# A change to a kernel

A Trainium2 kernel in raw Bass. Each change is traced through the code before it is run; then its result is given, and at the end why.

## The inputs

The reference program's inputs, by name, type and shape:

~~~text
x: float32 [32, 32, 128]
cond_64: float32 [32, 64]
L0_cond_wt: float32 [8, 128]
L0_cond_wg: float32 [8, 64]
L0_cond_w_gate: float32 [8, 128, 64]
L0_cond_w_up: float32 [8, 128, 64]
L0_cond_w_down: float32 [8, 64, 128]
L0_cond_sw_gate: float32 [128, 128]
L0_cond_sw_up: float32 [128, 128]
L0_cond_sw_down: float32 [128, 128]
L0_ffn_ln1_w: float32 [128]
L0_ffn_ln1_b: float32 [128]
L0_ffn_in_proj_w: float32 [384, 128]
L0_ffn_in_proj_b: float32 [384]
L0_ffn_out_proj_w: float32 [128, 128]
L0_ffn_out_proj_b: float32 [128]
L0_ffn_ln2_w: float32 [128]
L0_ffn_ln2_b: float32 [128]
L0_ffn_router_w: float32 [8, 128]
L0_ffn_w1: float32 [8, 128, 256]
L0_ffn_w2: float32 [8, 256, 128]
~~~

## The kernel

This version passes the check below. Parts that the changes do not touch are left out, as marked.

~~~python
from contextlib import ExitStack
import concourse.bass as bass
from concourse import mybir
F32 = mybir.dt.float32
F32R = mybir.dt.float32r
I32 = mybir.dt.int32
U32 = mybir.dt.uint32
ALU = mybir.AluOpType
ACT = mybir.ActivationFunctionType
AX_X = mybir.AxisListType.X
P = 128
HALVES = 2
BATCH = 32
SEQ = 32
D = 128
GROUPS = 4
GB = 4
N = GROUPS * P
NB = GROUPS * GB
E = 8
M = 64
CB = E * M // P + 1
ROUTED = CB - 1
SHARED = CB - 1
F = 256
FB = E * F // P
LAG = 3
LOW_TURN = 3
HEADS = 16
HD = D // HEADS
HG = 4
RT = HEADS // HG
EPS = 1e-5
LEAK = 0.01
MASKED = -1e30
RSQRT_SEED = 0x5F3759DF
HALLEY = 3 / 8
ROW_BQ, ROW_BK, ROW_BV, ROW_LN1W, ROW_LN1B, ROW_LN2W, ROW_LN2B = range(7)
ROW_WT, ROW_ROUTER, ROWS = 7, 15, 23
GROW_WG, GROWS = 32, 40
def build(nc, x, cond, wt, wg, w_gate, w_up, w_down, sw_gate, sw_up, sw_down, ln1_w, ln1_b, in_w, in_b,
          out_w, out_b, ln2_w, ln2_b, router_w, w1, w2, out):
    with ExitStack() as ctx:
        def sb(name, shape, dt=F32):
            return ctx.enter_context(nc.sbuf_tensor(name, shape, dt))
        def bank(name):
            return ctx.enter_context(nc.psum_tensor(name, [P, N], F32))
        def sem(name):
            return ctx.enter_context(nc.semaphore(name))
# ... lines 50 to 52 left out
        b_y = bank("b_y")
        b_s0 = bank("b_s0")
        b_s1 = bank("b_s1")
        b_t = bank("b_t")
        b_o = bank("b_o")
        b_s = [[b_s0, b_s1], [b_h0, b_h1]]
        b_tr = [b_t, b_w]
        b_ov = [b_o, b_y]
        b_h = [[b_s0, b_s1], [b_h1, b_s0, b_s1, b_h0]]
        b_we = [[b_t, b_h0], [b_w, b_t]]
        b_rt = [b_w, b_o, b_t, b_w]
        x_tok = sb("x_tok", [P, HALVES, GROUPS, D])
        rows = sb("rows", [ROWS, D])
# ... lines 66 to 73 left out
        wup_h, wup_l = sb("wup_h", [P, CB, P], F32R), sb("wup_l", [P, CB, P], F32R)
# ... lines 75 to 81 left out
        w2_h, w2_l = sb("w2_h", [P, FB, D], F32R), sb("w2_l", [P, FB, D], F32R)
        ident = sb("ident", [P, P])
        ident_r = sb("ident_r", [SEQ, GB, SEQ], F32R)
        causal = sb("causal", [SEQ, SEQ])
# ... lines 86 to 139 left out
        pool_const, pool_chain, pool_yb, pool_vx, pool_xo, pool_lo, pool_w1, pool_w2 = (
            sem(s) for s in ("pool_const", "pool_chain", "pool_yb", "pool_vx", "pool_xo",
                             "pool_lo", "pool_w1", "pool_w2"))
        act_cols, act_x, act_proj, act_g, act_gT, act_y, act_hT, act_qk, act_exp, act_pT = (
            sem(s) for s in ("act_cols", "act_x", "act_proj", "act_g", "act_gT", "act_y", "act_hT",
                             "act_qk", "act_exp", "act_pT"))
        act_aT, act_re, act_gel, act_yT, act_w1, act_w2, act_wh = (
            sem(s) for s in ("act_aT", "act_re", "act_gel", "act_yT", "act_w1", "act_w2", "act_wh"))
        dve_chain, dve_const, dve_xh, dve_x, dve_w, dve_gu, dve_split, dve_ld, dve_hn = (
            sem(s) for s in ("dve_chain", "dve_const", "dve_xh", "dve_x", "dve_w", "dve_gu", "dve_split",
                             "dve_ld", "dve_hn"))
        dve_hl, dve_kx, dve_dif, dve_att, dve_x1, dve_pm, dve_lo, dve_out, dve_qk = (
# ... lines 152 to 163 left out
        def low_done(k):
            mine = sum(i % FB % LOW_TURN == 0 for i in range(k + 1))
            return (dve_lo, mine) if k % FB % LOW_TURN == 0 else (pool_lo, k + 1 - mine)
        GT_SLOT = [0, 0, 1, 0]
        ORDER = [SHARED, 0, 1, 2, 3]
        block = ctx.enter_context(nc.Block())
        def tile_rows(ap, c, b):
            return ap.rearrange("s (c g b) h -> c b s g h", c=HALVES, g=GROUPS)[c, b]
        @block.sync
        def _(sp):
# ... lines 174 to 181 left out
            sp.dma_start(wdown[:, SHARED, :], sw_down).then_inc(ld_down, 16)
            for at, src in ((ROW_WT, wt), (ROW_BQ, in_b.rearrange("(k h) -> k h", k=3)), (ROW_LN1W, ln1_w.unsqueeze(0)),
                            (ROW_LN1B, ln1_b.unsqueeze(0)), (ROW_LN2W, ln2_w.unsqueeze(0)),
                            (ROW_LN2B, ln2_b.unsqueeze(0)), (ROW_ROUTER, router_w)):
                sp.dma_start(rows[at:at + src.shape[0], :], src).then_inc(ld_rows, 16)
            sp.dma_start(grows[0:GROW_WG, 0:M], cond).then_inc(ld_cond, 16)
# ... lines 188 to 202 left out
        def _(pool):
            chain = [0]
            def link(ins):
                chain[0] += 1
                ins.then_inc(pool_chain, 1)
                pool.wait_ge(pool_chain, chain[0])
            link(pool.memset(ident[:], 0.0))
            pool.affine_select(out=ident[:], in_=ident[:], compare_op=ALU.not_equal, fill=1.0, base=0,
                               pattern=[[-1, P]], channel_multiplier=1).then_inc(pool_const, 1)
            pool.memset(grows[:, M:D], 0.0).then_inc(pool_const, 1)
# ... lines 213 to 229 left out
            def residual_bias(c):
                pool.wait_ge(act_y, c + 1)
                if c == 0:
                    pool.wait_ge(ld_proj, 48)
                pool.wait_ge(act_hn, c + 1)
                pool.wait_ge(dve_hn, c + 1)
                pool.tensor_tensor(y_tok[:, c], y_tok[:, c], bo[:].unsqueeze(1).broadcast_to([P, GROUPS, D]),
                                   ALU.add).then_inc(pool_yb, 1)
            def spread_values(c, r):
                if r == 0:
                    pool.wait_ge(act_v, c + 1)
                if c:
                    pool.wait_ge(pe_pv, r + 1)
                pool.tensor_tensor(vx[:, :, r], vc[:, :, r].unsqueeze(2).broadcast_to([P, NB, HG, HD]),
                                   vmask[:].unsqueeze(1).broadcast_to([P, NB, HG, HD]),
                                   ALU.mult).then_inc(pool_vx, 1)
            def soft_sum(c, r):
# ... lines 247 to 259 left out
            def residual_in(c):
                pool.wait_ge(dve_x1, c + 1)
                pool.tensor_tensor(x_tok[:, c], x_tok[:, c], x1_tok[:, c], ALU.add).then_inc(pool_xo, 1)
            def ffn_low(c, i):
                k = FB * c + i
                if i % LOW_TURN == 0:
                    return
                pool.wait_ge(act_ph, k + 1)
                if k >= LAG:
                    pool.wait_ge(pe_y, k - LAG + 1)
                pool.tensor_tensor(p_l[:, k % LAG], pm[:, k % 2], p_h[:, k % LAG].bitcast(F32),
                                   ALU.subtract).then_inc(pool_lo, 1)
            def weight_low(which, i):
                full, high, low, src, dst = ((w1_s, w1_h, w1_l, act_w1, pool_w1), (w2_s, w2_h, w2_l, act_w2, pool_w2))[which]
                pool.wait_ge(src, i + 1)
                b = slice(4 * i, 4 * i + 4)
                pool.tensor_tensor(low[:, b], full[:, b], high[:, b].bitcast(F32), ALU.subtract).then_inc(dst, 1)
# ... lines 277 to 299 left out
        def _(act):
            act.dma_start(wgate[:, SHARED, :], sw_gate).then_inc(ld_shared, 16)
            act.dma_start(wup[:, SHARED, :], sw_up).then_inc(ld_shared, 16)
            def x_in(c):
                act.wait_ge(pe_x, c + 1)
                nc.scalar.copy(xT[:, c], b_s[0][c][:]).then_inc(act_x, 1)
            def gate_copy(c, n):
                k = CB * c + n
                act.wait_ge(pe_g, k + 1)
                if k >= 2:
                    act.wait_ge(dve_gu, k - 1)
                nc.scalar.copy(gate_s[:, k % 2], b_h0[:]).then_inc(act_g, 1)
            def norm_apply(j):
                slot, c = j // HALVES, j % HALVES
                act.wait_ge(dve_rs, j + 1)
                if c:
                    act.wait_ge(pe_hT, j)
                for g in range(GROUPS // 2):
                    ins = nc.scalar.activation(hn[:, slot, g], (y_tok, x1_tok)[slot][:, c, g], ACT.Identity,
                                               scale=lnw[:, 1, g:g + 1], bias=lnw[:, 3, g:g + 1])
                ins.then_inc(act_hn, 1)
            def route_exp(j, scale):
                act.wait_ge(dve_ld, j + 1)
                nc.scalar.activation(expo[:], rt[:, 0], ACT.Exp, scale=scale).then_inc(act_re, 1)
            def route_T(j):
                act.wait_ge(pe_gT, j + 1)
                nc.scalar.copy(gT[:, GT_SLOT[j]], b_rt[j][0:2 * E, :]).then_inc(act_gT, 1)
            def y_copy(c):
                act.wait_ge(pe_down, CB * (c + 1))
                nc.scalar.copy(y_tok[:, c].rearrange("p g h -> p (g h)"), b_y[:]).then_inc(act_y, 1)
            def norm_T(j):
                slot = j // HALVES
                w, b = ((ROW_LN1W, ROW_LN1B), (ROW_LN2W, ROW_LN2B))[slot]
                act.wait_ge(pe_hT, j + 1)
                if j == 1:
                    act.wait_ge(pe_k, 1)
                high = (hT_h[:], hT_h[:], h2_h[:, 0], h2_h[:, 1])[j]
                nc.scalar.activation(high, b_tr[j % HALVES][:], ACT.Identity, scale=cols[:, w:w + 1],
                                     bias=cols[:, b:b + 1]).then_inc(act_hh, 1)
                if j % HALVES:
                    act.wait_ge(dve_hl, j)
                    act.wait_ge(*((pe_v, 1) if slot == 0 else (pe_log, 3)))
                nc.scalar.activation(hT[:, slot], b_tr[j % HALVES][:], ACT.Identity, scale=cols[:, w:w + 1],
                                     bias=cols[:, b:b + 1]).then_inc(act_hT, 1)
            def q_copy(c):
                act.wait_ge(pe_q, c + 1)
                if c:
                    act.wait_ge(pe_s, RT * c)
                    act.wait_ge(dve_kx, c)
                nc.scalar.activation(qT[:], b_s[c][0][:], ACT.Identity, scale=1.0,
                                     bias=cols[:, ROW_BQ:ROW_BQ + 1])
            def k_copy(c):
                act.wait_ge(pe_k, c + 1)
                nc.scalar.activation(kT, b_s[c][1][:], ACT.Identity, scale=1.0,
                                     bias=cols[:, ROW_BK:ROW_BK + 1]).then_inc(act_k, 1)
            def k_spread(c):
                act.wait_ge(act_k, c + 1)
                for h in range(HG // 2):
                    ins = nc.scalar.mul(kx[:, h], kT, headmask[:, h:h + 1])
                ins.then_inc(act_qk, 1)
            def v_copy(c):
                act.wait_ge(pe_v, c + 1)
                if c:
                    act.wait_ge(pool_vx, RT * c)
                nc.scalar.copy(vc[:].rearrange("p b r d -> p (b r d)"), b_tr[c][:]).then_inc(act_v, 1)
            def soft_exp(c, r):
                act.wait_ge(dve_dif, RT * c + r + 1)
                nc.scalar.activation(prob[:, r], prob[:, r], ACT.Exp, scale=HD ** -0.5).then_inc(act_exp, 1)
            def prob_T(c, r):
                act.wait_ge(pe_pT, RT * c + r + 1)
                if c:
                    act.wait_ge(pe_pv, r + 1)
                nc.scalar.copy(probT[:, r], b_tr[c][:]).then_inc(act_pT, 1)
            def att_T(c):
                act.wait_ge(pe_aT, c + 1)
                if c:
                    act.wait_ge(pe_o, c)
                nc.scalar.activation(attT, b_s[c][0][:], ACT.Identity, scale=1.0,
                                     bias=cols[:, ROW_BV:ROW_BV + 1]).then_inc(act_aT, 1)
            def gelu(c, i):
                k = FB * c + i
                act.wait_ge(pe_h, k + 1)
                if k == 0:
                    act.wait_ge(pool_w1, FB // 4)
                if k >= 2:
                    act.wait_ge(dve_pm, k - 1)
                nc.scalar.activation(gel[:, k % 2], b_h[c][i % len(b_h[c])][:], ACT.Gelu).then_inc(act_gel, 1)
            def ffn_high(c, i):
                k = FB * c + i
                act.wait_ge(dve_pm, k + 1)
                if k >= LAG:
                    act.wait_ge(pe_y, k - LAG + 1)
                nc.scalar.copy(p_h[:, k % LAG], pm[:, k % 2]).then_inc(act_ph, 1)
            def y_out(c):
                act.wait_ge(pe_y, FB * (c + 1))
                if c:
                    act.wait_ge(pe_yT, c)
                nc.scalar.copy(yT[:], b_ov[c][:]).then_inc(act_yT, 1)
# ... lines 398 to 406 left out
            nc.scalar.copy(gcols[:], b_t[:, ROWS:ROWS + GROWS]).then_inc(act_cols, 1)
            nc.scalar.copy(cond4[:], b_t[:, ROWS:ROWS + GROW_WG].unsqueeze(1).broadcast_to([P, GB, SEQ])
                           ).then_inc(act_cols, 1)
            def w_high(which, i):
                high, full, ld, done = ((w1_h, w1_s, ld_w1, act_w1), (w2_h, w2_s, ld_w2, act_w2))[which]
                if i == 0:
                    act.wait_ge(ld, 16)
                nc.scalar.copy(high[:, 4 * i:4 * i + 4], full[:, 4 * i:4 * i + 4]).then_inc(done, 1)
# ... lines 415 to 420 left out
            act.wait_ge(pe_proj, 1)
            nc.scalar.copy(projT[:].rearrange("p k h -> p (k h)"), b_o[:]).then_inc(act_proj, 1)
            gate_copy(0, 2)
            route_T(0)
# ... lines 425 to 499 left out
        def _(dve):
            chain = [0]
            def link(ins):
                chain[0] += 1
                ins.then_inc(dve_chain, 1)
                dve.wait_ge(dve_chain, chain[0])
            def x_split(c):
                dve.wait_ge(act_x, c + 1)
                dve.tensor_copy(xT_h[:, c], xT[:, c]).then_inc(dve_xh, 1)
                dve.wait_ge(dve_xh, c + 1)
                dve.tensor_tensor(xT_l[:, c], xT[:, c], xT_h[:, c].bitcast(F32), ALU.subtract).then_inc(dve_x, 1)
            def w_low(i):
                full, high, low, b = ((wgate, wgate_h, wgate_l, slice(SHARED, CB)), (wup, wup_h, wup_l, slice(SHARED, CB)),
                                      (wgate, wgate_h, wgate_l, slice(0, SHARED)), (wup, wup_h, wup_l, slice(0, SHARED)))[i]
                dve.wait_ge(act_wh, i + 1)
                dve.tensor_tensor(low[:, b], full[:, b], high[:, b].bitcast(F32), ALU.subtract).then_inc(dve_w, 1)
            def wide(v):
                return v.unsqueeze(2).broadcast_to([P, GROUPS, E])
            def route_max(j):
                if j >= 1:
                    dve.wait_ge(act_re, j)
                dve.wait_ge(pe_log, j + 1)
                L = b_rt[j][:, 0:GROUPS * E].rearrange("p (g e) -> p g e", e=E)
                if j < HALVES:
                    if j == 0:
                        dve.wait_ge(act_lg, 1)
                    link(dve.tensor_tensor(logit[:], L, logit_g[:].unsqueeze(1).broadcast_to([P, GROUPS, E]), ALU.add))
                    L = logit[:]
                for g in range(GROUPS):
# ... lines 529 to 533 left out
                link(ins)
                ex = expert[:].unsqueeze(1).broadcast_to([P, GROUPS, E])
                for t in range(2):
                    ins = dve.tensor_tensor(rt[:, 1 + t], ex, wide(topi[:, :, t]), ALU.is_equal)
# ... lines 538 to 555 left out
            def gate_up(c, n):
                k = CB * c + n
                dve.wait_ge(act_g, k + 1)
                g = gate_s[:, k % 2]
                link(dve.scalar_tensor_tensor(leaky[:, k % 2], g, LEAK, g, ALU.mult, ALU.max))
                dve.wait_ge(pe_u, k + 1)
                if n == 2:
                    dve.wait_ge(pe_down, CB * c + 1)
                elif k > 2:
                    dve.wait_ge(dve_mid, k - 2 - (c and n > 2))
                dve.tensor_tensor(gu[:, k % 2], leaky[:, k % 2], b_h1[:], ALU.mult).then_inc(dve_gu, 1)
            def mids(c, n):
                k = ROUTED * c + n
                dve.wait_ge(dve_gu, CB * c + n + 2)
                dve.wait_ge(pe_wb, k + 1)
                if k >= 2:
                    dve.wait_ge(pe_down, CB * (c if n >= 2 else c - 1) + (n if n >= 2 else n + 4))
                dve.tensor_tensor(mid[:, n % 2], gu[:, (CB * c + n + 1) % 2], b_w[:], ALU.mult).then_inc(dve_mid, 1)
# ... lines 574 to 586 left out
            def norm_rsqrt(j):
                v, y, t, nb = (lnw[:, i] for i in range(4))
                link(dve.tensor_scalar(v, stat2[:, :, 1], EPS, None, ALU.add))
                link(dve.tensor_scalar(y.bitcast(I32), v.bitcast(I32), -0.5, float(RSQRT_SEED), ALU.mult, ALU.add))
                link(dve.tensor_tensor(t, y, y, ALU.mult))
                link(dve.tensor_tensor(t, t, v, ALU.mult))
                link(dve.scalar_tensor_tensor(nb, t, -10 / 3, t, ALU.add, ALU.mult))
                link(dve.scalar_tensor_tensor(y, nb, 5.0, y, ALU.add, ALU.mult))
                link(dve.tensor_tensor(t, y, y, ALU.mult))
                link(dve.scalar_tensor_tensor(t, t, -0.5 * HALLEY ** 3, v, ALU.mult, ALU.mult))
                link(dve.scalar_tensor_tensor(y, t, 1.5 * HALLEY, y, ALU.add, ALU.mult))
                dve.scalar_tensor_tensor(nb, stat2[:, :, 0], -1.0, y, ALU.mult, ALU.mult).then_inc(dve_rs, 1)
            def norm_apply(j):
                slot, c = j // HALVES, j % HALVES
                if c:
                    dve.wait_ge(pe_hT, j)
                for g in range(GROUPS // 2, GROUPS):
                    ins = dve.tensor_scalar(hn[:, slot, g], (y_tok, x1_tok)[slot][:, c, g], stat2[:, g, 0:1],
                                            lnw[:, 1, g:g + 1], ALU.subtract, ALU.mult)
                ins.then_inc(dve_hn, 1)
            def k_copy(c):
                dve.wait_ge(act_k, c + 1)
                if c:
                    dve.wait_ge(pe_s, RT * c)
                for h in range(HG // 2, HG):
                    ins = dve.tensor_scalar(kx[:, h], kT, headmask[:, h:h + 1], None, ALU.mult)
                ins.then_inc(dve_kx, 1)
            def norm_split(j):
                high, low = ((hT_h[:], hT_l[:]), (hT_h[:], hT_l[:]),
                             (h2_h[:, 0], h2_l[:, 0]), (h2_h[:, 1], h2_l[:, 1]))[j]
                dve.wait_ge(act_hT, j + 1)
                dve.tensor_tensor(low, hT[:, j // HALVES], high.bitcast(F32), ALU.subtract).then_inc(dve_hl, 1)
            def soft_max(c, r):
                dve.wait_ge(pe_s, RT * c + r + 1)
                s = b_s[c][r % 2][:].rearrange("p (q t) -> p q t", t=SEQ)
                link(dve.tensor_reduce(mx[:, r], s, AX_X, ALU.max))
                if c:
                    dve.wait_ge(pe_pT, RT * (c - 1) + r + 1)
                    if r < RT - 1:
                        dve.wait_ge(pool_sum, r + 1)
                dve.tensor_tensor(prob[:, r].rearrange("p (q t) -> p q t", t=SEQ), s,
                                  mx[:, r].unsqueeze(2).broadcast_to([P, GROUPS * HG, SEQ]),
                                  ALU.subtract).then_inc(dve_dif, 1)
            def last_sum(c):
                dve.wait_ge(act_exp, RT * (c + 1))
                dve.tensor_reduce(psum[:, :, RT - 1], prob[:, RT - 1].rearrange("p (g h t) -> p g h t", g=GROUPS, h=HG),
                                  AX_X, ALU.add).then_inc(dve_sum, 1)
            def attend(c):
                dve.wait_ge(pool_sum, (RT - 1) * (c + 1))
                dve.wait_ge(dve_sum, c + 1)
                link(dve.reciprocal(rsum[:], psum[:].rearrange("p g r h -> p (g r h)")))
                dve.wait_ge(pe_pv, RT * (c + 1))
                if c:
                    dve.wait_ge(pe_aT, c)
                dve.tensor_tensor(att.rearrange("p g (n d) -> p (g n) d", d=HD),
                                  b_ov[c][:].rearrange("p (q d) -> p q d", d=HD),
                                  rsum[:].unsqueeze(2).broadcast_to([P, GROUPS * HEADS, HD]),
                                  ALU.mult).then_inc(dve_att, 1)
            def residual(c):
                dve.wait_ge(pe_o, c + 1)
                dve.wait_ge(pool_yb, c + 1)
                dve.tensor_tensor(x1_tok[:, c], b_s[c][1][:].rearrange("p (g h) -> p g h", h=D), y_tok[:, c],
                                  ALU.add).then_inc(dve_x1, 1)
                dve.wait_ge(dve_x1, c + 1)
            def ffn(c, i):
                k = FB * c + i
                dve.wait_ge(act_gel, k + 1)
                if i % 2 == 0:
                    dve.wait_ge(pe_wb, ROUTED * HALVES + E * c + i // 2 + 1)
                if k >= 2:
                    dve.wait_ge(act_ph, k - 1)
                    dve.wait_ge(*low_done(k - 2))
                dve.tensor_tensor(pm[:, k % 2], gel[:, k % 2], b_we[c][i // 2 % len(b_we[c])][:],
                                  ALU.mult).then_inc(dve_pm, 1)
            def ffn_low(c, i):
                k = FB * c + i
                if i % LOW_TURN:
                    return
                dve.wait_ge(act_ph, k + 1)
                dve.wait_ge(dve_pm, k + 1)
                if k >= LAG:
                    dve.wait_ge(pe_y, k - LAG + 1)
                dve.tensor_tensor(p_l[:, k % LAG], pm[:, k % 2], p_h[:, k % LAG].bitcast(F32),
                                  ALU.subtract).then_inc(dve_lo, 1)
            def finish(c):
                dve.wait_ge(pe_yT, c + 1)
                dve.wait_ge(pool_xo, c + 1)
                dve.tensor_tensor(o_tok[:, c], b_ov[c][:].rearrange("p (g h) -> p g h", h=D), x_tok[:, c],
                                  ALU.add).then_inc(dve_out, 1)
# ... lines 676 to 683 left out
            for dst, src in ((sel_r, sel), (causal_r, causal[:])):
                dve.tensor_copy(dst[:], src).then_inc(dve_const, 1)
            dve.tensor_copy(ident_r[:], ident[0:SEQ, 0:SEQ].unsqueeze(1).broadcast_to([SEQ, GB, SEQ])
                            ).then_inc(dve_const, 1)
            dve.tensor_copy(selp_r[:].rearrange("k j (u m) -> k (j u) m", m=M), sel[:, :, 0:M]).then_inc(dve_const, 1)
# ... lines 689 to 770 left out
                    finish(0)
            ffn_low(1, FB - 1)
            finish(1)
        @block.tensor
        def _(pe):
            def three(dst, wh, wl, xh, xl, first, last, before_low=None):
                pe.matmul(dst, wh, xh, start=first, stop=False)
                pe.matmul(dst, wl, xh, start=False, stop=False)
                if before_low:
                    pe.wait_ge(*before_low)
                return pe.matmul(dst, wh, xl, start=False, stop=last)
            def keep_warm(bank, n):
                for _i in range(n):
                    pe.matmul(bank[:], wgate_h[:, SHARED], wup_h[:, 0:N // P].rearrange("k j p -> k (j p)"),
                              start=True, stop=True, skip_group_check=True)
            def x_T(c):
                pe.wait_ge(ld_x[c], 16 * GB)
                for g in range(GROUPS):
                    ins = pe.transpose(b_s[0][c][:, g * P:(g + 1) * P], x_tok[:, c, g], ident[:])
                ins.then_inc(pe_x, 1)
            def block_gate(c, n):
                k, j = CB * c + n, ORDER[n]
                if k < 2:
                    pe.wait_ge(dve_w, 2 * k + 2)
                if n == 0:
                    pe.wait_ge(dve_xh, c + 1)
                if k >= 1:
                    pe.wait_ge(act_g, k)
                three(b_h0[:], wgate_h[:, j], wgate_l[:, j], xT_h[:, c], xT_l[:, c], True, True,
                      (dve_x, c + 1) if n == 0 else None).then_inc(pe_g, 1)
            def block_up(c, n):
                k, j = CB * c + n, ORDER[n]
                if k >= 1:
                    pe.wait_ge(dve_gu, k)
                three(b_h1[:], wup_h[:, j], wup_l[:, j], xT_h[:, c], xT_l[:, c], True, True).then_inc(pe_u, 1)
            def weights_up(c, n):
                j = ORDER[n + 1]
                if n == 0:
                    pe.wait_ge(act_gT, c + 1)
                if c or n:
                    pe.wait_ge(dve_mid, ROUTED * c + n)
                pe.matmul(b_w[:], selp_r[:, j], gT[:, 0], start=True, stop=True).then_inc(pe_wb, 1)
            def block_down(c, n):
                j = ORDER[n]
                if n == 0:
                    pe.wait_ge(dve_gu, CB * c + 1)
                    if c == 0:
                        pe.wait_ge(ld_down, 32)
                    else:
                        pe.wait_ge(act_y, c)
                else:
                    pe.wait_ge(dve_mid, ROUTED * c + n)
                src = gu[:, CB * c % 2] if n == 0 else mid[:, (n - 1) % 2]
                for g in range(GROUPS):
                    ins = pe.matmul(b_y[:, g * D:(g + 1) * D], src[:, g * P:(g + 1) * P], wdown[:, j],
                                    start=(n == 0 and g == 0), stop=(n == CB - 1), skip_group_check=True)
                ins.then_inc(pe_down, 1)
            def cond_logits(c):
                if c == 0:
                    pe.wait_ge(act_cols, 1)
                else:
                    pe.wait_ge(act_proj, 1)
                pe.wait_ge(act_x, c + 1)
                for g in range(GROUPS):
                    ins = pe.matmul(b_rt[c][:, g * E:(g + 1) * E], xT[:, c, g * P:(g + 1) * P],
                                    cols[:, ROW_WT:ROW_WT + E], start=True, stop=True)
                ins.then_inc(pe_log, 1)
            def condition_logits():
                pe.wait_ge(act_cols, 3)
                pe.matmul(b_t[:, 0:E], cond4[:].rearrange("k b s -> k (b s)"), gcols[:, GROW_WG:GROWS],
                          start=True, stop=True).then_inc(pe_lg, 1)
            def route_T(j):
                pe.wait_ge(dve_split, j + 1)
                for g in range(GROUPS):
                    ins = pe.transpose(b_rt[j][0:2 * E, g * P:(g + 1) * P], wsplit[:, g].bitcast(F32), ident[:])
                ins.then_inc(pe_gT, 1)
            def norm_T(j):
                pe.wait_ge(act_hn, j + 1)
                pe.wait_ge(dve_hn, j + 1)
                pe.wait_ge(*((act_lg, 1), (dve_mid, 2 * ROUTED), (act_pT, RT), (act_pT, 2 * RT))[j])
                for g in range(GROUPS):
                    ins = pe.transpose(b_tr[j % HALVES][:, g * P:(g + 1) * P], hn[:, j // HALVES, g], ident[:])
                ins.then_inc(pe_hT, 1)
            def qk(c):
                pe.wait_ge(dve_qk, 2)
                pe.wait_ge(act_hh, c + 1)
                pe.wait_ge(*((act_x, 2), (act_g, 2 * CB))[c])
                three(b_s[c][0][:], qkT_h[:, 0], qkT_l[:, 0], hT_h[:], hT_l[:], True, True,
                      (dve_hl, c + 1)).then_inc(pe_q, 1)
                if c:
                    pe.wait_ge(dve_gu, 2 * CB)
                three(b_s[c][1][:], qkT_h[:, 1], qkT_l[:, 1], hT_h[:], hT_l[:], True, True).then_inc(pe_k, 1)
            def values_up(c):
                pe.wait_ge(act_hT, c + 1)
                wv = projT[:, 2].rearrange("p (r h d) -> p h r d", r=RT, h=HG)
                for b in range(NB):
                    for h in range(HG):
                        ins = pe.matmul(b_tr[c][h * SEQ:(h + 1) * SEQ, b * RT * HD:(b + 1) * RT * HD],
                                        hT[:, 0, b * SEQ:(b + 1) * SEQ], wv[:, h], start=True, stop=True)
                ins.then_inc(pe_v, 1)
            def scores(c, r):
                if r == 0:
                    pe.wait_ge(act_qk, c + 1)
                    pe.wait_ge(dve_kx, c + 1)
                elif r >= 2:
                    pe.wait_ge(dve_dif, RT * c + r - 1)
                dst = b_s[c][r % 2]
                pe.matmul(dst[:], ident_r[:].rearrange("k b s -> k (b s)"),
                          causal_r[:].unsqueeze(1).broadcast_to([SEQ, GROUPS * HG, SEQ]),
                          start=True, stop=False, skip_group_check=True)
                ch = slice(r * HG * HD, (r + 1) * HG * HD)
                for g in range(GROUPS):
                    for b in range(GB):
                        col = (g * GB + b) * SEQ
                        ins = pe.matmul(dst[b * SEQ:(b + 1) * SEQ, g * HG * SEQ:(g + 1) * HG * SEQ],
                                        qT[ch, col:col + SEQ], kx[ch, :, col:col + SEQ],
                                        start=False, stop=True, skip_group_check=True)
                ins.then_inc(pe_s, 1)
            def prob_T(c, r):
                pe.wait_ge(act_exp, RT * c + r + 1)
                if r == 0:
                    pe.wait_ge(act_v, c + 1)
                else:
                    pe.wait_ge(act_pT, RT * c + r)
                for g in range(GROUPS):
                    ins = pe.transpose(b_tr[c][:, g * P:(g + 1) * P], prob[:, r, g * P:(g + 1) * P], ident[:])
                ins.then_inc(pe_pT, 1)
            def values(c, r):
                pe.wait_ge(act_pT, RT * c + r + 1)
                pe.wait_ge(pool_vx, RT * c + r + 1)
                if r == 0:
                    pe.wait_ge(*((dve_split, 2), (act_y, 2))[c])
                    if c == 0:
                        pe.wait_ge(act_gT, 2)
                w = HG * HD
                for g in range(GROUPS):
                    for b in range(GB):
                        q = g * GB + b
                        ins = pe.matmul(b_ov[c][b * SEQ:(b + 1) * SEQ, g * D + r * w:g * D + (r + 1) * w],
                                        probT[:, r, q * SEQ:(q + 1) * SEQ], vx[:, q, r], start=True, stop=True)
                ins.then_inc(pe_pv, 1)
            def att_T(c):
                pe.wait_ge(dve_att, c + 1)
                for g in range(GROUPS):
                    ins = pe.transpose(b_s[c][0][:, g * P:(g + 1) * P], att[:, g], ident[:])
                ins.then_inc(pe_aT, 1)
            def project(c):
                pe.wait_ge(act_aT, c + 1)
                for g in range(GROUPS):
                    ins = pe.matmul(b_s[c][1][:, g * D:(g + 1) * D], attT[:, g * P:(g + 1) * P], projT[:, 3],
                                    start=True, stop=True)
                ins.then_inc(pe_o, 1)
            def ffn_logits(c):
                pe.wait_ge(act_hT, c + 3)
                for g in range(GROUPS):
                    ins = pe.matmul(b_rt[HALVES + c][:, g * E:(g + 1) * E], hT[:, 1, g * P:(g + 1) * P],
                                    cols[:, ROW_ROUTER:ROW_ROUTER + E], start=True, stop=True)
                ins.then_inc(pe_log, 1)
            def ffn_up(c, i):
                k = FB * c + i
                banks = b_h[c]
                if c == 0:
                    if i % 4 == 0:
                        pe.wait_ge(pool_w1, i // 4 + 1)
                if i == 0:
                    pe.wait_ge(act_hh, c + 3)
                if i < len(banks):
                    pe.wait_ge(*((act_aT, 1), (dve_x1, 1))[i] if c == 0 else
                               ((dve_x1, HALVES), (act_gel, FB - 1), (act_gel, FB), (dve_pm, FB))[i])
                else:
                    pe.wait_ge(act_gel, k - len(banks) + 1)
                three(banks[i % len(banks)][:], w1_h[:, i], w1_l[:, i], h2_h[:, c], h2_l[:, c], True, True,
                      (dve_hl, c + 3) if i == 0 else None).then_inc(pe_h, 1)
            def ffn_weights(c, e):
                banks = b_we[c]
                if e == 0:
                    pe.wait_ge(act_gT, HALVES + c + 1)
                if (c, e) == (0, 1):
                    pe.wait_ge(act_aT, HALVES)
                elif (c, e) == (1, 1):
                    pe.wait_ge(dve_pm, FB - 2)
                elif e >= len(banks):
                    pe.wait_ge(dve_pm, FB * c + 2 * (e - len(banks)) + 2)
                pe.matmul(banks[e % len(banks)][:], sel_r[:, e], gT[:, GT_SLOT[HALVES + c]], start=True,
                          stop=True).then_inc(pe_wb, 1)
            def ffn_down(c, i):
                k = FB * c + i
                pe.wait_ge(act_ph, k + 1)
                if c == 0 and i % 4 == 0:
                    pe.wait_ge(pool_w2, i // 4 + 1)
                if i == 0:
                    pe.wait_ge(dve_att, c + 1)
                three(b_ov[c][:], w2_h[:, i], w2_l[:, i], p_h[:, k % LAG], p_l[:, k % LAG], i == 0, i == FB - 1,
                      low_done(k)).then_inc(pe_y, 1)
            def y_T(c):
                pe.wait_ge(act_yT, c + 1)
                for g in range(GROUPS):
                    ins = pe.transpose(b_ov[c][:, g * P:(g + 1) * P], yT[:, g * P:(g + 1) * P], ident[:])
                ins.then_inc(pe_yT, 1)
            pe.wait_ge(pool_const, 1)
            for _i in range(4):
                pe.matmul(b_o[:], ident[:], ident[:].unsqueeze(1).broadcast_to([P, N // P, P]), start=True, stop=True,
                          skip_group_check=True)
            x_T(0)
            block_gate(0, 0)
            block_up(0, 0)
            pe.wait_ge(ld_rows, 7 * 16)
            pe.wait_ge(ld_cond, 2 * 16)
            pe.wait_ge(pool_const, 2)
            pe.transpose(b_t[:, 0:ROWS], rows[:], ident[0:ROWS, 0:ROWS])
            pe.transpose(b_t[:, ROWS:ROWS + GROWS], grows[:], ident[0:GROWS, 0:GROWS]).then_inc(pe_cols, 1)
            block_gate(0, 1)
            block_up(0, 1)
            condition_logits()
            cond_logits(0)
            block_down(0, 0)
            x_T(1)
            pe.wait_ge(ld_proj, 3 * 16)
            for k in range(4):
                ins = pe.transpose(b_o[:, k * P:(k + 1) * P], proj[:, k], ident[:])
            ins.then_inc(pe_proj, 1)
            block_gate(0, 2)
            block_up(0, 2)
            route_T(0)
            weights_up(0, 0)
            cond_logits(1)
            block_gate(0, 3)
            block_up(0, 3)
            block_down(0, 1)
            weights_up(0, 1)
            block_gate(0, 4)
            block_up(0, 4)
            block_down(0, 2)
            weights_up(0, 2)
            block_gate(1, 0)
            block_up(1, 0)
            block_down(0, 3)
            weights_up(0, 3)
            block_gate(1, 1)
            block_up(1, 1)
            block_down(0, 4)
            block_gate(1, 2)
            block_up(1, 2)
            block_gate(1, 3)
            block_down(1, 0)
            norm_T(0)
            block_up(1, 3)
            qk(0)
            values_up(0)
            route_T(1)
            weights_up(1, 0)
            scores(0, 0)
            block_down(1, 1)
            weights_up(1, 1)
            block_gate(1, 4)
            block_up(1, 4)
            weights_up(1, 2)
            scores(0, 1)
            block_down(1, 2)
            weights_up(1, 3)
            block_down(1, 3)
            prob_T(0, 0)
            block_down(1, 4)
            scores(0, 2)
            pe.wait_ge(act_y, 2)
            keep_warm(b_y, 3)
            values(0, 0)
            prob_T(0, 1)
            scores(0, 3)
            keep_warm(b_y, 2)
            values(0, 1)
            norm_T(1)
            keep_warm(b_y, 7)
            prob_T(0, 2)
            keep_warm(b_y, 4)
            values(0, 2)
            qk(1)
            prob_T(0, 3)
            values_up(1)
            values(0, 3)
            keep_warm(b_y, 3)
            att_T(0)
            scores(1, 0)
            keep_warm(b_y, 1)
            project(0)
            scores(1, 1)
            keep_warm(b_y, 1)
            prob_T(1, 0)
            scores(1, 2)
            keep_warm(b_y, 1)
            values(1, 0)
            prob_T(1, 1)
            scores(1, 3)
            values(1, 1)
            pe.wait_ge(act_aT, 1)
            keep_warm(b_s0, 2)
            norm_T(2)
            keep_warm(b_s0, 6)
            ffn_logits(0)
            prob_T(1, 2)
            ffn_up(0, 0)
            values(1, 2)
            prob_T(1, 3)
            ffn_up(0, 1)
            values(1, 3)
            route_T(2)
            att_T(1)
            ffn_weights(0, 0)
            for i in range(2, FB + LAG):
                if i == 3:
                    project(1)
                if i < FB:
                    ffn_up(0, i)
                    if i % 2 == 0:
                        ffn_weights(0, i // 2)
                if i >= LAG:
                    ffn_down(0, i - LAG)
                if i == 9:
                    norm_T(3)
                if i == 11:
                    ffn_logits(1)
                if i == 15:
                    route_T(3)
                if i == FB:
                    ffn_up(1, 0)
                if i == FB + 1:
                    ffn_up(1, 1)
            ffn_weights(1, 0)
            ffn_weights(1, 1)
            y_T(0)
            for i in range(2, FB + LAG):
                if i < FB:
                    ffn_up(1, i)
                    if i % 2 == 0 and i >= 4:
                        ffn_weights(1, i // 2)
                if i >= LAG:
                    ffn_down(1, i - LAG)
            y_T(1)
_INS = ['x', 'cond_64', 'L0_cond_wt', 'L0_cond_wg', 'L0_cond_w_gate', 'L0_cond_w_up', 'L0_cond_w_down',
        'L0_cond_sw_gate', 'L0_cond_sw_up', 'L0_cond_sw_down', 'L0_ffn_ln1_w', 'L0_ffn_ln1_b',
        'L0_ffn_in_proj_w', 'L0_ffn_in_proj_b', 'L0_ffn_out_proj_w', 'L0_ffn_out_proj_b', 'L0_ffn_ln2_w',
        'L0_ffn_ln2_b', 'L0_ffn_router_w', 'L0_ffn_w1', 'L0_ffn_w2']
def kernel(**inputs):
    import numpy as _np
    import concourse.bacc as _bacc
    from concourse import mybir as _mybir
    from concourse.bass_utils import run_bass_kernel_spmd as _run
    nc = _bacc.Bacc("TRN2", target_bir_lowering=False, num_devices=1)
    arrays, args = {}, []
    for name in _INS:
        a = _np.ascontiguousarray(inputs[name])
        arrays[f"in_{name}"] = a
        args.append(nc.dram_tensor(f"in_{name}", a.shape, _mybir.dt.from_np(a.dtype), kind="ExternalInput").ap())
    shape = inputs['x'].shape
    args.append(nc.dram_tensor("out_0", shape, _mybir.dt.float32, kind="ExternalOutput").ap())
    build(nc, *args)
    r = _run(nc, [arrays], core_ids=[0])
    return r.results[0]["out_0"]
~~~

## The check

Each version is built for the chip and then run in the instruction-level simulator with its race detector on. The run must end, and the outputs must be finite and agree with the reference within bounds. A version can fail by a data race, a semaphore race, a deadlock, NaN or inf, wrong values, a read of memory that it has not written, or a refusal by the build. The simulator fills memory that was never written with NaN and refuses most reads of bytes that still belong to an earlier tile.

## Change 1, to the kernel above

~~~diff
--- before.py
+++ after.py
@@ -972,16 +972,21 @@
                 pe.matmul(b_o[:], ident[:], ident[:].unsqueeze(1).broadcast_to([P, N // P, P]), start=True, stop=True,
                           skip_group_check=True)
             x_T(0)
+            pe.wait_ge(dve_w, 2)
+            keep_warm(b_o, 3)
             block_gate(0, 0)
             block_up(0, 0)
+            keep_warm(b_o, 2)
             pe.wait_ge(ld_rows, 7 * 16)
             pe.wait_ge(ld_cond, 2 * 16)
             pe.wait_ge(pool_const, 2)
             pe.transpose(b_t[:, 0:ROWS], rows[:], ident[0:ROWS, 0:ROWS])
             pe.transpose(b_t[:, ROWS:ROWS + GROWS], grows[:], ident[0:GROWS, 0:GROWS]).then_inc(pe_cols, 1)
+            keep_warm(b_o, 2)
             block_gate(0, 1)
             block_up(0, 1)
             condition_logits()
+            keep_warm(b_o, 1)
             cond_logits(0)
             block_down(0, 0)
             x_T(1)
~~~

### Trace

1. Hunks, in order, all on the PE queue:
 - After `x_T(0)`: a new `pe.wait_ge(dve_w, 2)`, then `keep_warm(b_o, 3)`.
 - After `block_up(0, 0)`: `keep_warm(b_o, 2)`.
 - After the `grows` transpose: `keep_warm(b_o, 2)`.
 - After `condition_logits()`: `keep_warm(b_o, 1)`.
 Each call writes bank b_o and reads `wgate_h[:, SHARED]` and `wup_h[:, 0:N // P]`. No semaphore is incremented.

2. The new wait: can it hang? `block_gate(0, 0)` has k = 0 and already does `pe.wait_ge(dve_w, 2 * k + 2)`, which is 2. Only `keep_warm` stands between the new wait and that one, and it signals nothing. `x_T(0)` with its `pe_x` increment still comes before. The value 2 was already needed at this point with the same PE work behind it, so no cycle is added.

3. Operand shapes. N = GROUPS * P = 512, so N // P = 4. CB = 8*64//128 + 1 = 5 and SHARED = 4. The moving operand is `wup_h[:, 0:4]`, which is 4 x 128 = 512 columns, one bank. The stationary operand is `wgate_h[:, 4]`, 128 columns. Both are F32R in SBUF and the output is an F32 PSUM bank, as in `three`. The instruction is legal in form.

4. Bank b_o: does a dummy write damage live data? Before the change it holds only the four ident matmuls. Its next use is the `proj` transposes, followed by `.then_inc(pe_proj, 1)`. ACT reads b_o after `act.wait_ge(pe_proj, 1)`. All added calls precede those transposes on PE, and the Trainium skill's PSUM page says PSUM writes from matmuls land in issue order. Later contents of b_o, `cond_logits(1)` in b_rt[1] and `values(0, r)`, come after too. In the printed lines, no reader of b_o falls in this window. Each dummy has start=True and nothing accumulates across it, so b_o closes.

5. Stationary operand: who writes `wgate_h[:, 4]`, and is it ordered? In `w_low(i)`, i = 0 handles `(wgate, wgate_h, wgate_l, slice(SHARED, CB))` after `act.wh` count 1, that is `dve.wait_ge(act_wh, i + 1)`, and then increments dve_w to 1. With `dve_w >= 2` the high part of wgate block 4 is complete. This operand is covered by the new wait.

6. Moving operand: who writes `wup_h[:, 0:4]`? The table in `w_low` reads:
 - i = 0: wgate, block 4
 - i = 1: wup, block 4
 - i = 2: wgate, blocks 0..3
 - i = 3: wup, `slice(0, SHARED)`, blocks 0..3
 The i = 3 entry waits for `act_wh` 4 before it reads `wup_h[:, 0:4]`, and raises dve_w to 4. The value 2 therefore covers only wup block 4, which is not in the range 0:4 at all. The ACT lines that produce the high parts are left out, but the counts show their guard: act_wh 4 for this slice.

7. Does any other PE wait cover it before the dummies? Waits passed so far are pool_const 1, ld_x[0], dve_w 2. `block_gate(0, 0)` adds dve_xh 1 and dve_x 1; `block_up(0, 0)` has k = 0 and adds none. Then come ld_rows 112, ld_cond 32, pool_const 2. Of these, dve_xh and dve_x come from `x_split(0)`, which waits on `act_x`. No printed line puts the write of wup blocks 0..3 before any of them. The first wait for that slice is in `block_gate(0, 1)`: k = 1, `2 * k + 2` = 4. Thus the 3 + 2 + 2 dummies before it read `wup_h[:, 0:4]` with nothing ordering them after its writer.

8. The last call, `keep_warm(b_o, 1)` after `condition_logits()`, follows the dve_w 4 wait, so both operands are complete. The original `keep_warm` calls also come after that point. They stay sound, and the fault is confined to the first three calls.

9. What the early read meets: if the slice is not yet written, the matmul takes NaN fill and puts it in b_o, which the `proj` transposes overwrite before ACT reads it. The output would probably stay right. Does the reverse order exist, with the writer waiting for these reads? The printed lines raise no PE semaphore that frees wup_h, so read and write are unordered both ways.

10. Weighing: the missing order between the PE read of `wup_h[:, 0:4]` and its producing write exists on every schedule, while reading unwritten bytes depends on timing. The forecast is a data race at the first `keep_warm(b_o, 3)`, with an unwritten or NaN read as the nearest alternative. Deadlock and bank damage are closed by steps 2 and 4.

Verdict before the run: it fails with a data race (chance of passing: 4 in 100).

### Result

The version read memory that it had not written, or went out of bounds.

~~~text
RuntimeError: Attempt to read data for sbuf tensor wup_h (id: 17) accessed memory that's uninitialized
~~~

## Trying a fix

Steps 6 and 7 found it. The message's `wup_h` (id 17) is the moving operand `wup_h[:, 0:N // P]`, blocks 0 to 3, read behind `dve_w` 2. The repair reads block `SHARED` instead, which that count covers, so the early dummies stay in place.

~~~diff
--- before.py
+++ after.py
@@ -782,5 +782,5 @@
             def keep_warm(bank, n):
                 for _i in range(n):
-                    pe.matmul(bank[:], wgate_h[:, SHARED], wup_h[:, 0:N // P].rearrange("k j p -> k (j p)"),
+                    pe.matmul(bank[:], wgate_h[:, SHARED], wup_h[:, SHARED].unsqueeze(1).broadcast_to([P, N // P, P]),
                               start=True, stop=True, skip_group_check=True)
             def x_T(c):
~~~

Both operands now lie in block 4, whose high parts precede `dve_w` 2; `block_up(0, 0)` already reads `wup_h[:, SHARED]` behind that count. The broadcast gives 4 x 128 = 512 columns, a form used with `ident` and `causal_r`. All `keep_warm` calls get it, with no new wait or count. The remaining risk is a left-out use of `b_o` in the early window, which looks unlikely. Chance of passing: 93 in 100.

The patched version passed the check.

The run confirms that `keep_warm` with `wup_h[:, SHARED]` passes the check (the patched version was not run on a chip). The patch cures the fault and keeps every added call. Later `keep_warm` calls, sound before, now read block 4 as well. That no left-out line uses `b_o` in the early window was a guess.

## Why change 1 failed

The deciding rule, that a matmul's read of never-written operand bytes is refused, comes from the check and the message. Before the change, every `keep_warm` call came after `block_gate(0, 1)`, whose wait is `2 * k + 2` = 4 for k = 1, the count that covers blocks 0..3 of wup.

On a chip the operand could be stale, but the product goes only to b_o. The `proj` transposes overwrite all four 128-column parts before ACT reads after `pe_proj`. By the code only the checker objects; not run.

The trace in hindsight. Steps 6 and 7 reached the missing order, and seven dummies before `block_gate(0, 1)` is the right count. Step 10 chose the wrong failure: "reading unwritten bytes depends on timing", so it ranked the race first and the unwritten read only as the nearest alternative. The printed `w_low` table puts wup blocks 0..3 last of four, while PE is released at count 2, directly before the read. That made a read ahead of the first write the likely event, and such a read stops the run at once. Whether ACT had already written the slice rests partly on lines left out, so this was a strong likelihood, not a certainty. Step 9 had named the event but judged only its effect on the output, although the read itself is what the check refuses.

To carry over. When a warm-up matmul is moved earlier, map each operand slice to a semaphore count that covers that slice; a higher count of the same semaphore serves as well. If the first write of the slice comes later in the fill sequence than the count waited for, expect an uninitialized read before a race report, even if the result is discarded.
